# A change to a kernel

A Trainium2 kernel in raw Bass. Each change is traced through the code before it is run; then its result is given, and at the end why.

## The inputs

From the reference program:

~~~python
kernel_name = 'mk_audio_tower_d1_tok_audfeat256_r4_81ca60'
~~~

The reference program's inputs, by name, type and shape:

~~~text
x: float32 [16, 750, 64]
L0_tok_W_in: float32 [2, 64, 64]
L0_tok_b_in: float32 [2, 64]
L0_tok_W_out: float32 [2, 64, 64]
L0_tok_b_out: float32 [2, 64]
L0_tok_core_diag: float32 [64]
L0_tok_conv_filter: float32 [15]
L0_attn_ln_g: float32 [64]
L0_attn_ln_b: float32 [64]
L0_attn_fwd_w_ih: float32 [192, 64]
L0_attn_fwd_w_hh: float32 [192, 64]
L0_attn_fwd_b_ih: float32 [192]
L0_attn_fwd_b_hh: float32 [192]
L0_attn_rev_w_ih: float32 [192, 64]
L0_attn_rev_w_hh: float32 [192, 64]
L0_attn_rev_b_ih: float32 [192]
L0_attn_rev_b_hh: float32 [192]
L0_attn_gate_w: float32 [64, 128]
L0_attn_gate_b: float32 [64]
L0_attn_out_w: float32 [64, 64]
L0_attn_out_b: float32 [64]
L0_ffn_Wq_pk: float32 [64, 512]
L0_ffn_pk_keys: float32 [2, 64, 8, 32]
L0_ffn_Wq: float32 [64, 512]
L0_ffn_keys_table: float32 [32768, 64]
L0_ffn_values_table: float32 [32768, 64]
L0_ffn_Wo: float32 [512, 64]
~~~

## The kernel

This version passes the check below. Parts that the changes do not touch are left out, as marked.

~~~python
from contextlib import ExitStack
import numpy as np
import concourse.bass as bass
from concourse import mybir
ALU = mybir.AluOpType
ACT = mybir.ActivationFunctionType
AX_X = mybir.AxisListType.X
F32 = mybir.dt.float32
U32 = mybir.dt.uint32
B, T_IN, D = 16, 750, 64
TAPS, STRIDE = 15, 2
T = (T_IN - 1) // STRIDE + 1
PAD = TAPS // 2
PAIRS = B // 2
H, K, NK = 8, 16, 64
TT = 125
NT = T // TT
BLK = T_IN // TT
EPS = 1e-5
LOWEST = -3.0e38
# ... lines 21 to 23 left out
for _a in range(K):
    _nb = K // (_a + 1)
    if SEGMENTS and SEGMENTS[-1][2] == _nb:
        SEGMENTS[-1][1] += 1
    else:
# ... lines 29 to 36 stand in the diff
HALF = CHUNKS // 2
STEPS = DH * HALF
PIECE = 8
SLOTS = 4
HEADS = NT * H
FIELDS = [
    ("ident", 128), ("mean", 128), ("vecs", 4 + 3 + TAPS + 3), ("gate_lo", 128), ("gate_hi", 128),
    ("diff_lo", 128), ("diff_hi", 128), ("pick_lo", 128), ("pick_hi", 128), ("outw", 128),
    ("mask8", 8), ("iota", CAND), ("causal", T + TT), ("headoff", GH), ("wq", 512), ("wo", 512),
# ... lines 46 to 50 left out
HALVES = [("pick", CHUNKS * 128), ("iota_keys", NK * K), ("ident", 128), ("rank", K)]
WIDTH = sum(w for _, w in FIELDS)
EARLY_WIDTH = sum(w for _, w in EARLY)
# ... lines 54 to 58 left out
def fields(tensor, names):
    views, at = {}, 0
    for name, width in names:
        views[name] = tensor[:, at:at + width]
        at += width
    return views
def build(nc, x, pack, early, halves, table, dense, minus, out):
    kd = nc.dram_tensor("key_sums", (DH, 68, NK * NK), F32).ap()
    hu = nc.dram_tensor("rows_in", (2, B, D, T), F32).ap()
    with ExitStack() as ctx:
        cst = ctx.enter_context(nc.sbuf_tensor("cst", [128, WIDTH], F32))
        keymat = ctx.enter_context(nc.sbuf_tensor("keymat", [64, 1024], F32))
        ps = ctx.enter_context(nc.psum_tensor("ps", [128, 8, 512], F32))
        col = fields(cst, FIELDS)
        with ExitStack() as until_mix:
            hist = until_mix.enter_context(nc.sbuf_tensor("hist", [128, T, B], F32))
            resall = until_mix.enter_context(nc.sbuf_tensor("resall", [128, PAIRS, T], F32))
            with ExitStack() as until_gru:
                def sb(name, shape):
                    return until_gru.enter_context(nc.sbuf_tensor(name, shape, F32))
                first = sb("early", [128, EARLY_WIDTH])
                core = sb("core", [128, 1])
# ... lines 81 to 88 left out
def token_mixer(nc, x, packs, csts, col, core, steps, resall, ps):
    vec = col["vecs"]
    with ExitStack() as ctx:
        def sb(name, shape):
            return ctx.enter_context(nc.sbuf_tensor(name, shape, F32))
        def sem(name):
            return ctx.enter_context(nc.semaphore(name))
# ... lines 96 to 127 left out
        def _(sp):
            for dst, src in zip(csts, packs):
                sp.dma_start(dst[:], src[:]).then_inc(s_cst, 16)
            with sp.Fori(0, PAIRS // 2) as g:
                for u in range(2):
                    sp.wait_ge(s_tr, g * 2 + (u + 1))
                    for half in range(2):
                        src = x[bass.ds(g * 2 + (u + 8 * half), 1)].rearrange("o (p k) d -> p (o k) d", k=BLK)
                        sp.dma_start(xin[u][:, :, half, :], src).then_inc(s_x[u], 16)
        @block.tensor
        def _(pe):
            pe.wait_ge(s_cst, 32)
            nc.tensor.nop().then_inc(s_tr, 2)
            banks = [ps[:, 4 * u:4 * u + 4, :] for u in range(2)]
            def layer(g, u, k, weight, src):
                for j in range(2):
                    mm = nc.tensor.matmul(banks[u][:, 2 + j, 0:T], weight, src[:, j * T:(j + 1) * T],
                                          start=True, stop=True)
                mm.then_inc(s_mm, 1)
# ... lines 147 to 182 left out
        def _(act):
# ... lines 184 to 186 left out
            with act.Fori(0, PAIRS // 2) as g:
                def tanh(g, u, k, dst):
                    act.wait_ge(s_mm, g * 8 + (2 * k + u + 1))
                    src = ps[:, 4 * u + 2:4 * u + 4, 0:T]
# ... lines 191 to 209 left out
                for u in range(2):
# ... lines 211 to 213 left out
                    nc.scalar.copy(steps[0:64, :, bass.ds(g * 2 + (u + 8), 1)], xn[u][64:128, :].unsqueeze(2)).then_inc(s_put, 1)
# ... lines 215 to 224 left out
        def _(dve):
# ... lines 226 to 229 left out
            nc.vector.nop().then_inc(s_xn, 2)
            nc.vector.nop().then_inc(s_cen, 2)
            nc.vector.nop().then_inc(s_put, 2)
            nc.vector.nop().then_inc(s_put2, 2)
            dve.wait_ge(s_pad, 4)
            with dve.Fori(0, PAIRS // 2) as g:
# ... lines 236 to 258 left out
                for v in range(2):
                    for u in range(2):
                        dve.wait_ge(s_stat, g * 8 + (4 * v + u + 1))
                        src = (hT, nrm)[v][u]
# ... lines 263 to 286 left out
def gru(nc, col, steps, states, ps):
    N = 2 * B
    with ExitStack() as ctx:
        def sb(name, shape):
            return ctx.enter_context(nc.sbuf_tensor(name, shape, F32))
        def sem(name):
            return ctx.enter_context(nc.semaphore(name))
# ... lines 294 to 311 left out
        which = ctx.enter_context(nc.sbuf_tensor("which", [128, N], BF16))
# ... lines 313 to 319 left out
        def run(eng, step):
            step(0, 0, True)
            with eng.Fori(0, rounds) as i:
                for j in range(UNROLL):
                    step(i * UNROLL + (j + 1), (j + 1) % 2, False)
        @block.tensor
        def _(pe):
            def step(s, k, first):
                xs = steps[:, bass.ds(s, 1), :].rearrange("p o b -> p (o b)")
                bank = [ps[0:64, 4 * k + q, 0:N] for q in range(4)]
# ... lines 330 to 347 left out
                nc.tensor.matmul(bank[0], whh[0], hmov[:, 1 - k, :], start=False, stop=True).then_inc(s_r, 1)
                nc.tensor.matmul(bank[2], whh[2], hmov[:, 1 - k, :], start=False, stop=True).then_inc(s_n, 1)
                nc.tensor.matmul(bank[1], whh[1], hmov[:, 1 - k, :], start=False, stop=True).then_inc(s_z, 1)
# ... lines 351 to 353 left out
        def _(act):
            def step(s, k, first):
# ... lines 356 to 363 left out
        def _(dve):
# ... lines 365 to 384 left out
            def step(s, k, first):
# ... lines 386 to 408 left out
def turn_and_fold(nc, col, states, hist, keymat, ps):
    with nc.semaphore("b_key_product") as s_mm, nc.semaphore("b_copied") as s_cp, nc.Block() as block:
        @block.tensor
        def _(pe):
            for k in range(4):
                last = nc.tensor.matmul(ps[0:64, k, 0:256], col["wqpkT"][:, k * 64:(k + 1) * 64],
                                        col["keys"][:, k * 256:(k + 1) * 256], start=True, stop=True)
            last.then_inc(s_mm, 1)
        @block.scalar
        def _(act):
            nc.scalar.copy(hist[0:64], states[:, :, 0:B]).then_inc(s_cp, 1)
            act.wait_ge(s_mm, 1)
            nc.scalar.copy(keymat[:].rearrange("p (k n) -> p k n", k=4), ps[0:64, 0:4, 0:256]).then_inc(s_cp, 1)
# ... lines 422 to 426 left out
def mix(nc, col, hist, resall, keymat, minus, kd, hu, ps):
    vec = col["vecs"]
    with ExitStack() as ctx:
        def sb(name, shape):
            return ctx.enter_context(nc.sbuf_tensor(name, shape, F32))
        def sem(name):
            return ctx.enter_context(nc.semaphore(name))
# ... lines 434 to 441 left out
        s_gp, s_g, s_dp, s_m1, s_m2 = (sem(n) for n in ("m_gate_product", "m_gate", "m_diff_product", "m_gated", "m_mixed"))
# ... lines 443 to 447 left out
        def _(sp):
            for h in range(DH):
                sp.wait_ge(s_k, h + 1)
                sp.dma_start(kd[h, 0:64, :], sums[:, h].rearrange("p a b -> p (a b)")).then_inc(s_st, 16)
                sp.dma_start(kd[h, 64:68, :], minus[h]).then_inc(s_st, 16)
            for p in range(PAIRS):
                sp.wait_ge(s_h, p + 1)
                sp.dma_start(hu[0, p], hh[0:64, p, :]).then_inc(s_st, 16)
                sp.dma_start(hu[0, p + PAIRS], hh[64:128, p, :]).then_inc(s_st, 16)
                sp.wait_ge(s_u, p + 1)
                sp.dma_start(hu[1, p], uu[0:64, p, :]).then_inc(s_st, 16)
                sp.dma_start(hu[1, p + PAIRS], uu[64:128, p, :]).then_inc(s_st, 16)
            sp.wait_ge(s_st, 16 * (2 * DH + 4 * PAIRS))
# ... lines 461 to 468 left out
        def _(pe):
# ... lines 470 to 472 left out
            for i in range(PAIRS + 3):
                if i < PAIRS:
                    if i >= 2:
                        pe.wait_ge(s_g, i - 1)
# ... lines 477 to 480 left out
                    both(3, "pick", i).then_inc(s_dp, 1)
# ... lines 482 to 500 left out
        def _(act):
            for i in range(PAIRS + 3):
                if i < PAIRS:
                    act.wait_ge(s_gp, i + 1)
                    nc.scalar.activation(gate[:, i, :], ps[:, i % 2, 0:T], ACT.Sigmoid,
                                         bias=vec[:, V_GATEB:V_GATEB + 1]).then_inc(s_g, 1)
# ... lines 507 to 520 left out
        def _(dve):
            for i in range(PAIRS + 3):
                if i < PAIRS:
                    dve.wait_ge(s_g, i + 1)
# ... lines 525 to 542 left out
                    dve.wait_ge(s_r, p + 1)
                    dve.wait_ge(s_c, p + 1)
                    nc.vector.tensor_tensor(uu[:, p, :], cen[:, p, :], sd[:, p % 2, :], ALU.mult).then_inc(s_u, 1)
SLICES = [
    ("max_a", 1.1), ("max_b", 1.1), ("where_a", 1.75), ("where_b", 1.45), ("where_c", 1.45),
# ... lines 548 to 566 stand in the diff
    def slot(which, earliest, key):
        at = earliest
        while at in bank[which]:
            at += 1
        bank[which][at] = key
        return at
    for m in range(len(ITEMS)):
        slot(0, SIM_AT[m], ("sim", m))
        slot(1, TURN_AT[m], ("turn_probs", m))
    for h in range(H):
# ... lines 577 to 590 stand in the diff
                        "ready": act.get(("log", c), 0) + 1}.get(name, 0)
            put((name, c), cost, earliest)
            here = dve[name, c]
            if name == "nwhere_c" and c + 1 < NT:
                score.append(max(slot(0, here + 1, ("score", c + 1)), slot(1, here + 1, ("score2", c + 1))))
            if name == "exponents":
# ... lines 597 to 607 stand in the diff
    name, i = key
    front = name in ("score", "score2", "rank", "turn")
    if kind == "prologue":
        return front
    if kind == "epilogue":
        return name in ("sim", "turn_probs") and i < OLD or name == "value" and i in (7, 0, 1, 2, 3)
    if front:
        return kind != "last"
    if kind == "first":
        return not (name in ("sim", "turn_probs") and i < OLD or name == "value" and i in (7, 0, 1, 2, 3))
    return True
def ordinals(units):
    tables = []
    for first in units:
        table = {}
        for kind in ("prologue", "first", "mid", "last", "epilogue"):
            keys = [key for key, at in sorted(first.items(), key=lambda x: x[1]) if present(key, kind)]
            table[kind] = {key: i + 1 for i, key in enumerate(keys)}
        tables.append(table)
    return tables
def attention(nc, cst, keymat, halves, table, dense, kd, hu, out, ps):
    ident = cst["ident"]
    dve_at, act_at, units = places()
# ... lines 631 to 636 stand in the diff
        BF16 = mybir.dt.bfloat16
        def sb(name, shape, dt=F32):
            return ctx.enter_context(nc.sbuf_tensor(name, shape, dt))
        def sem(name):
            return ctx.enter_context(nc.semaphore(name))
        rows = sb("rows", [128, PAIR_ROWS, 2 * D])
        wmat = sb("wmat", [128, NT, PAIR_ROWS, 8])
        idxT = sb("idxT", [128, NT, PAIR_ROWS], U32)
        kvT = sb("kvT", [128, H, T])
        kvg = sb("kvg", [128, GH, T])
        vout = sb("vout", [TT, H, NT, D])
        ktab = sb("ktab", [68, SLOTS, PIECE * 128])
        dtab = sb("dtab", [128, SLOTS, PIECE * 128])
# ... lines 650 to 652 left out
        u_front, u_dense = sb("u_front", [68, T]), sb("u_dense", [68, T])
        h_now = sb("h_now", [64, T])
        rank_front, rank_dense = sb("rank_front", [128, DH, T], BF16), sb("rank_dense", [128, DH, T], BF16)
# ... lines 656 to 658 left out
        topf = sb("topf", [TT, 2, GH, K])
        topb = sb("topb", [TT, 2, DH, K], BF16)
        cs = sb("cs", [TT, H, CAND])
        ci = sb("ci", [TT, GH, CAND])
        fin = sb("fin", [TT, H, K])
        posi = sb("posi", [TT, GH, K], U32)
        posf = sb("posf", [TT, GH, K])
        hot = sb("hot", [TT, 2, K, CAND])
        idxf = sb("idxf", [TT, GH, K])
        idxd = sb("idxd", [TT, 2, GH, K])
        ew = sb("ew", [TT, H, K])
        ewd = sb("ewd", [TT, 2, GH, K])
        esum = sb("esum", [TT, H])
        einv = sb("einv", [TT, GH])
# ... lines 673 to 685 left out
        osb = sb("osb", [TT, NT, D])
        hv = fields(half, HALVES)
        pick = hv["pick"].rearrange("p (c k) -> p c k", c=CHUNKS)
        s_half, s_passed = sem("c_halves_loaded"), sem("c_passed")
        s_row, s_h = sem("c_rows_loaded"), sem("c_residual_loaded")
        s_piece = [sem(f"c_piece_loaded{i}") for i in range(SLOTS)]
        s_cur = sem("c_row_promoted")
        s_X, s_D, s_ex, s_w, s_main, s_acc = (sem(n) for n in ("d_exponent", "d_rank_sum", "d_exp", "d_weight", "d_product", "d_head_copied"))
        s_empty = [sem("c_bank5_emptied"), sem("c_bank6_emptied")]
# ... lines 695 to 697 left out
        s_eq, s_rk = sem("c_rank_ones"), sem("c_rank_product")
        s_fi, s_ft, s_um, s_fT = sem("c_indices_and_weights"), sem("c_turned"), sem("c_max_rows_copied"), sem("c_turned_copied")
        s_g = [sem(f"c_gathered{g}") for g in range(NG)]
        s_rf, s_kg = sem("c_row_slots_used"), sem("c_kv_promoted")
        s_av, s_aq = sem("c_vout_product"), sem("c_q_product")
# ... lines 703 to 721 stand in the diff
            batch(B - 1, "last")
            for p in range(TURN_AT[OLD] + 1):
                step(p, "epilogue", B)
        def nothing(*_):
            pass
        def is_first(f, upto):
            return isinstance(f, int) and f < upto
        def emptied(which, kind, n, key, before=0):
            sz = size[which]
            after_first = sz["prologue"] + sz["first"]
            rank = order[which][kind][key] - before
            if kind == "prologue":
                return rank
            if kind == "first":
                return sz["prologue"] + rank
            if kind == "epilogue":
                return after_first + (B - 2) * sz["mid"] + sz["last"] + rank
            return n * sz["mid"] + (after_first - sz["mid"] + rank)
        def items(at, p, kind):
            return [m for m in range(len(ITEMS)) if at[m] == p and present(("sim", m), kind)]
        def count(n, m):
            return n * len(ITEMS) + (m - OLD)
        def here(which, p, kind):
            return [key for key, at in units[which].items() if at == p and present(key, kind)]
        def settle(eng):
            eng.sem_inc(s_passed, 1)
        @block.sync
        def _(sp):
            def row(b):
                sp.dma_start(u_front[0:64, :], hu[1, bass.ds(b, 1)].rearrange("o d t -> (o d) t")).then_inc(s_row, 16)
            def piece(i):
                h, part = i // 4, slice((i % 4) * PIECE * 128, (i % 4 + 1) * PIECE * 128)
                sp.dma_start(ktab[:, i % SLOTS, :], kd[h, :, part]).then_inc(s_piece[i % SLOTS], 16)
                sp.dma_start(dtab[:, i % SLOTS, :], dense[h, :, part]).then_inc(s_piece[i % SLOTS], 16)
            def store(n):
                sp.wait_ge(s_osb, n)
                dst = out[bass.ds(n - 1, 1)].rearrange("o (c t) d -> t (o c) d", c=NT)
                sp.dma_start(dst, osb[:]).then_inc(s_out, 16)
            def batch(n, kind):
# ... lines 761 to 766 stand in the diff
                        store(n)
                    if not (kind == "last" and i + SLOTS >= 4 * DH):
                        sp.wait_ge(s_main, n * STEPS + 4 * (i + 1))
                        piece((i + SLOTS) % (4 * DH))
            row(0)
            for i in range(SLOTS):
                piece(i)
            batch(0, "first")
            with sp.Fori(0, B - 2) as i:
                batch(i + 1, "mid")
            batch(B - 1, "last")
            store(B)
            sp.wait_ge(s_out, 16 * (B + 1))
        @block.gpsimd
        def _(pool):
            pool.dma_start(half[:], halves[:]).then_inc(s_half, 16)
            with pool.Fori(0, B) as n:
# ... lines 784 to 792 stand in the diff
                            ).then_inc(s_g[g], 16)
        @block.tensor
# ... lines 795 to 801 stand in the diff
                    pe.wait_ge(s_empty[which], emptied(which, kind, n, key, before=1))
            def front(p, kind, b, f0):
                n = b - 1
                for which in range(2):
                    for key in here(which, p, kind):
                        name, c = key
                        f = f0 + c
                        if name == "score":
                            free(0, kind, n, key)
                            pe.wait_ge(s_row, b * 16 + 16)
                            mm(ps[0:TT, 5, :], u_front[0:64, c * TT:(c + 1) * TT], keymat[:, 0:512]).then_inc(s_fs, 1)
                        if name == "score2":
                            free(1, kind, n, key)
                            pe.wait_ge(s_row, b * 16 + 16)
                            mm(ps[0:TT, 6, :], u_front[0:64, c * TT:(c + 1) * TT], keymat[:, 512:1024]).then_inc(s_fs2, 1)
                        if name == "rank":
                            free(1, kind, n, key)
                            pe.wait_ge(s_eq, f + 1)
                            for h in range(DH):
                                for a in range(4):
                                    last = mm(ps[:, 6, h * TT:(h + 1) * TT], eq4[:, h, :, :, a].rearrange("p s k -> p (s k)"),
                                              hv["ident"][0:TT, 0:TT], start=(a == 0), stop=(a == 3))
                            last.then_inc(s_rk, 1)
                        if name == "turn":
                            free(1, kind, n, key)
                            pe.wait_ge(s_fi, f + 1)
                            nc.tensor.transpose(ps[0:68, 6, 0:TT], mz[:], ident[0:TT, 0:TT])
                            nc.tensor.transpose(ps[:, 6, 128:128 + TT], idxd[:].rearrange("p s h k -> p (s h k)"), ident[0:TT, 0:TT])
                            nc.tensor.transpose(ps[:, 6, 256:256 + TT], ewd[:].rearrange("p s h k -> p (s h k)"),
                                                ident[0:TT, 0:TT]).then_inc(s_ft, 1)
            def exponent(n, p):
# ... lines 833 to 851 stand in the diff
                if p % HALF == 0:
                    pe.wait_ge(s_acc, n * DH + (p // HALF + 1))
                for j in range(2):
                    at = (p % 4) * 2 + j
# ... lines 856 to 874 stand in the diff
                    pe.wait_ge(s_acc, n * DH + 1)
                elif h >= GH:
                    pe.wait_ge(s_acc, n * DH + (h - GH + 2))
                else:
                    pe.wait_ge(s_kg, n)
            def query(h, kind, n):
                free(0, kind, n, ("query", h))
                settle(pe)
                mm(ps[0:64, 5, 0:T], cst["wq"][0:64, h * D:(h + 1) * D], u_dense[0:64, :]).then_inc(s_aq, 1)
            def value(h, kind, n):
                free(0, kind, n, ("value", h))
                kv_ready(h, n)
                for c in range(NT):
                    last = mm(ps[0:TT, 5, c * D:(c + 1) * D], kvT[64:128, h, c * TT:(c + 1) * TT],
                              cst["wo"][64:128, h * D:(h + 1) * D])
                last.then_inc(s_av, 1)
            def sim(m, kind, n):
                h, c = ITEMS[m]
                free(0, kind, n, ("sim", m))
                kv_ready(h, n)
                mm(ps[0:TT, 5, 0:(c + 1) * TT], qt[:, h, c * TT:(c + 1) * TT], kvT[0:64, h, 0:(c + 1) * TT]).then_inc(s_s, 1)
            def turn_probs(m, kind, n):
                h, c = ITEMS[m]
                free(1, kind, n, ("turn_probs", m))
                pe.wait_ge(s_dg, count(n, m) + 1)
                for j in range(c + 1):
                    last = mm(ps[0:TT, 6, j * TT:(j + 1) * TT], prob[:, m % 2, j * TT:(j + 1) * TT], dg[:, m % 2, :])
                last.then_inc(s_tp, 1)
            def weigh(m, kind, n):
                h, c = ITEMS[m]
                pe.wait_ge(s_empty[1], emptied(1, kind, n, ("turn_probs", m)))
                if c == 0:
                    pe.wait_ge(s_empty[0], emptied(0, kind, n, ("value", h)))
                if m == OLD:
                    pe.wait_ge(s_h, n * 16 + 16)
                    if kind != "first":
                        pe.wait_ge(s_osb, n)
                    mm(ps[0:TT, 7, 0:NT * D], cst["causal"][0:64, 0:TT], cst["wq"][0:64, 0:NT * D], start=True, stop=False)
                    for j in range(NT):
                        mm(ps[0:TT, 7, j * D:(j + 1) * D], h_now[:, j * TT:(j + 1) * TT], ident[0:64, 0:D], start=False, stop=False)
                for j in range(c + 1):
                    last = mm(ps[0:TT, 7, c * D:(c + 1) * D], probT[:, m % 2, j * TT:(j + 1) * TT], vout[:, h, j, :],
# ... lines 917 to 933 stand in the diff
                    if name == "query":
                        query(i, kind, n)
                    if name == "value":
                        value(i, kind, n)
                    if name == "turn_probs":
                        turn_probs(i, kind, n)
                    if name == "eat":
# ... lines 941 to 949 stand in the diff
                n = b - 1
                flat = sc[:].rearrange("p g k -> p (g k)")
                for key in here(0, p - 1, kind) + here(1, p - 1, kind):
                    name, c = key
                    f = f0 + c
                    if name == "score":
# ... lines 956 to 958 left out
                        nc.scalar.copy(flat[:, 0:512], ps[0:TT, 5, :]).then_inc(s_empty[0], 1)
                    if name == "score2":
# ... lines 961 to 963 left out
                        nc.scalar.copy(flat[:, 512:1024], ps[0:TT, 6, :]).then_inc(s_empty[1], 1)
                    if name == "rank":
                        act.wait_ge(s_rk, f + 1)
                        nc.scalar.copy(rank_front[:, :, c * TT:(c + 1) * TT],
                                       ps[:, 6, 0:DH * TT].rearrange("p (h t) -> p h t", h=DH)).then_inc(s_empty[1], 1)
                    if name == "turn":
                        act.wait_ge(s_ft, f + 1)
                        nc.scalar.copy(u_front[64:68, c * TT:(c + 1) * TT], ps[64:68, 6, 0:TT]).then_inc(s_um, 1)
                for c in range(NT):
# ... lines 973 to 976 left out
                    if act_at["log", c] == p:
                        act.wait_ge(s_es, f + 1)
                        nc.scalar.activation(lnz[:], esum[:, GH:H], ACT.Ln).then_inc(s_ln, 1)
            def promote(b, kind):
# ... lines 981 to 1007 stand in the diff
            def value(h, n):
                act.wait_ge(s_av, n * H + (value_order[h] - 4))
                nc.scalar.copy(vout[:, h].rearrange("p c d -> p (c d)"), ps[0:TT, 5, 0:NT * D]).then_inc(s_empty[0], 1)
            def softmax(m, kind, n):
                J = (ITEMS[m][1] + 1) * TT
                act.wait_ge(s_empty[0], emptied(0, kind, n, ("sim", m)))
                if not (kind == "first" and m < OLD + 2):
# ... lines 1015 to 1020 left out
            def turn_probs(m, n):
                J = (ITEMS[m][1] + 1) * TT
                act.wait_ge(s_tp, count(n, m) + 1)
                nc.scalar.copy(probT[:, m % 2, 0:J], ps[0:TT, 6, 0:J]).then_inc(s_empty[1], 1)
            def step(p, kind, n):
                if kind != "epilogue":
                    exponentials(n, p)
                if p % HALF == 1 and not (kind == "first" and p == 1) and not (kind == "epilogue" and p > 1):
                    dense_head(p // HALF - 1, n)
                for m in items(TURN_AT, p, kind):
                    scaled_identity(m, n)
                for m in items(SIM_AT, p - 2, kind):
                    softmax(m, kind, n)
                for name, i in here(0, p - 1, kind) + here(1, p - 1, kind):
# ... lines 1035 to 1039 left out
                        turn_probs(i, n)
                    if name == "eat":
                        gathered(i, n)
                if p == TURN_AT[OLD - 1] + 2 and kind != "first":
                    act.wait_ge(s_o, n)
# ... lines 1045 to 1053 stand in the diff
            nc.vector.nop().then_inc(s_out, 16)
            nc.vector.memset(mz[:], 0.0)
            dve.wait_ge(s_half, 16)
            nc.vector.tensor_copy(wgt[:, :, 0, :], hv["rank"][0:TT].unsqueeze(1).broadcast_to([TT, DH, K])).then_inc(s_fd, 1)
            LINKS = 42
            links = [0]
            def front(p, kind, b, f0):
                n = b - 1
                for c in range(NT):
# ... lines 1063 to 1068 left out
                    def best8(values, best, groups, half, linked_after):
                        for g in groups:
                            last = nc.vector.max(best[:, g, 8 * half:8 * half + 8], values[:, g, :])
                        if linked_after:
                            link(last)
                    def where8(values, best, where, groups, half):
                        for g in groups:
                            last = nc.vector.max_index(where[:, g, 8 * half:8 * half + 8], best[:, g, 8 * half:8 * half + 8],
                                                       values[:, g, :])
                        return last
                    def strike8(values, best, groups, half):
                        for g in groups:
                            last = nc.vector.match_replace(values[:, g, :], best[:, g, 8 * half:8 * half + 8], values[:, g, :], LOWEST)
                        return last
                    def add_lists(src, dst, heads, a0, a1):
                        at = 0
                        for a, na, nb in SEGMENTS:
                            o = dst[:, :, at:at + na * nb]
# ... lines 1087 to 1095 left out
                            last = nc.vector.tensor_tensor(o, x0, x1, ALU.add)
                            at += na * nb
                        return last
                    now = {name for name, _ in SLICES if dve_at[name, c] == p}
                    for name, _ in SLICES:
                        if name not in now:
                            continue
                        if name == "max_a":
                            links[0] = 0
                            dve.wait_ge(s_empty[0], emptied(0, kind, n, ("score", c)))
                            dve.wait_ge(s_empty[1], emptied(1, kind, n, ("score2", c)))
# ... lines 1107 to 1138 left out
                        if name == "lists":
# ... lines 1140 to 1142 left out
                            link(nc.vector.tensor_copy(topb[:], sides[:, :, GH:H, :]))
                            dve.wait_ge(s_fd, f * LINKS + links[0])
                            nc.vector.tensor_tensor(topf[:, 0], topf[:, 0],
                                                    cst["headoff"][0:TT].unsqueeze(2).broadcast_to([TT, GH, K]), ALU.add)
# ... lines 1147 to 1149 left out
                        if name == "cand_rows":
                            linked()
                            link(add_lists(topf, ci, GH, topf[:, 0], topf[:, 1]))
# ... lines 1153 to 1156 left out
                        if name == "best_where":
                            linked()
                            settle(dve)
                            where8(cs, fin, posi, range(GH), 0)
# ... lines 1161 to 1166 left out
                        if name == "best_last":
                            linked()
                            settle(dve)
                            where8(cs, fin, posi, range(GH), 1)
                            link(strike8(cs, fin, range(GH, H), 1))
                        if name == "exponents":
# ... lines 1173 to 1175 left out
                            link(nc.vector.tensor_scalar(sel[:], cs[:, GH:H, :], LOWEST, None, ALU.is_equal))
                        if name == "counts":
# ... lines 1178 to 1181 left out
                            for at, width in ((24, 5), (29, 4), (33, 3)):
                                linked()
                                link(nc.vector.tensor_tensor(sel[:, :, 0:width], sel[:, :, 0:width], sel[:, :, at:at + width], ALU.add))
                            linked()
                            link(nc.vector.tensor_tensor(sel[:, :, 0:2], sel[:, :, 0:2], more[:, :, 0:2], ALU.add))
                            linked()
# ... lines 1188 to 1195 stand in the diff
                            link(nc.vector.tensor_tensor(eq[:], topb[:, :, h, :].unsqueeze(2).broadcast_to([TT, 2, NK, K]),
                                                         hv["iota_keys"][0:TT].rearrange("p (k a) -> p k a", a=K).unsqueeze(1).broadcast_to([TT, 2, NK, K]),
# ... lines 1198 to 1203 stand in the diff
                            if h == 0 and not is_first(f, 1):
                                dve.wait_ge(s_rk, f)
                            folded = nc.vector.tensor_tensor(eq4[:, h], eq[:, :, :, 0:4], eq[:, :, :, 4:8], ALU.add)
                            if h == DH - 1:
                                folded.then_inc(s_eq, 1)
                            else:
                                link(folded)
                        if name == "weights":
# ... lines 1212 to 1214 left out
                            link(nc.vector.reciprocal(einv[:], esum[:, 0:GH]))
                            linked()
                            link(nc.vector.tensor_tensor(ewd[:], ew[:, 0:GH, :].unsqueeze(1).broadcast_to([TT, 2, GH, K]),
                                                         einv[:].unsqueeze(1).unsqueeze(3).broadcast_to([TT, 2, GH, K]), ALU.mult))
# ... lines 1219 to 1233 left out
                        if name == "ready":
                            linked()
                            nc.vector.tensor_copy(idxd[:], idxf[:].unsqueeze(1).broadcast_to([TT, 2, GH, K]))
                            dve.wait_ge(s_ln, f + 1)
                            assert links[0] == LINKS, links[0]
                            nc.vector.tensor_tensor(mz[:, 64:68], fin[:, GH:H, 0], lnz[:], ALU.add).then_inc(s_fi, 1)
# ... lines 1240 to 1246 stand in the diff
                        for lo, at in ((0, 256), (64, 256 + last)):
                            done = nc.vector.tensor_tensor(
                                wmat[lo:lo + 64, c], ps[lo:lo + 64, 6, at:at + PAIR_ROWS].unsqueeze(2).broadcast_to([64, PAIR_ROWS, 8]),
                                cst["mask8"][lo:lo + 64].unsqueeze(1).broadcast_to([64, PAIR_ROWS, 8]), ALU.mult)
                        done.then_inc(s_empty[1], 1)
            def weight(n, p):
                dve.wait_ge(s_D, n * STEPS + (p + 1))
                dve.wait_ge(s_ex, n * STEPS + (p + 1))
                nc.vector.scalar_tensor_tensor(w[:, p % 2, :, :], ps[:, 2:4, 0:T], float(K), ex[:, p % 2, :, :],
                                               ALU.is_gt, ALU.mult).then_inc(s_w, 1)
            def mask(m, kind, n):
# ... lines 1258 to 1260 left out
                if not (kind == "first" and m < OLD + 2):
                    dve.wait_ge(s_e, count(n, m) - 1)
                settle(dve)
                nc.vector.tensor_tensor_reduce(sm[:, m % 2, 0:J], ps[0:TT, 5, 0:J], cst["causal"][0:TT, T - c * TT:T + TT],
                                               1.0, HIGHEST, ALU.add, ALU.min, mx[:, 0, m:m + 1]).then_inc(s_empty[0], 1)
            def invert(m, n):
                dve.wait_ge(s_e, count(n, m) + 1)
                nc.vector.reciprocal(mx[:, 2, m:m + 1], mx[:, 1, m:m + 1]).then_inc(s_ri, 1)
            def step(p, kind, n):
                if kind != "epilogue":
                    weight(n, p)
                for m in items(SIM_AT, p - 3, kind):
# ... lines 1273 to 1279 stand in the diff
    pack, early, halves, minus = pack_constants(inputs)
    rows = np.concatenate([inputs["L0_ffn_keys_table"], inputs["L0_ffn_values_table"]], axis=1)
    dense = rows[GH * NK * NK:].reshape(DH, CHUNKS, 128, 2 * D).transpose(0, 2, 1, 3).reshape(DH, 128, CHUNKS * 2 * D)
    arrays = {"x_dram": np.ascontiguousarray(inputs["x"]), "pack_dram": pack, "early_dram": early, "halves_dram": halves,
              "table_dram": np.ascontiguousarray(rows[:GH * NK * NK]), "dense_dram": np.ascontiguousarray(dense),
              "minus_dram": minus}
    nc = Bacc("TRN2", target_bir_lowering=False, num_devices=1)
    args = [nc.dram_tensor(name, a.shape, mybir.dt.from_np(a.dtype), kind="ExternalInput").ap()
            for name, a in arrays.items()]
# ... lines 1289 to 1292 left out
def pack_constants(inputs):
    w = {k[3:]: np.asarray(v) for k, v in inputs.items() if k != "x"}
# ... lines 1295 to 1319 left out
    for side in ("ih", "hh"):
        f["w" + side] = np.concatenate([w[f"attn_fwd_w_{side}"].T, w[f"attn_rev_w_{side}"].T])
        rows = np.zeros((128, 192), np.float32)
        for i in (0, 32, 64):
            rows[i], rows[i + 1] = w[f"attn_fwd_b_{side}"], w[f"attn_rev_b_{side}"]
# ... lines 1325 to 1347 left out
    at = np.arange(128)
    pick = np.zeros((128, CHUNKS, 128), np.float32)
# ... lines 1350 to 1365 left out
~~~

## The check

Each version is built for the chip and then run in the instruction-level simulator with its race detector on. The run must end, and the outputs must be finite and agree with the reference within bounds. A version can fail by a data race, a semaphore race, a deadlock, NaN or inf, wrong values, a read of memory that it has not written, or a refusal by the build. The simulator fills memory that was never written with NaN and refuses most reads of bytes that still belong to an earlier tile.

## Change 1, to the kernel above

~~~diff
--- before.py
+++ after.py
@@ -29,8 +29,9 @@
         SEGMENTS.append([_a, 1, _nb])
 CAND = sum(na * nb for _, na, nb in SEGMENTS)
 PAIR_ROWS = (TT + 1) // 2
-GROUP = 9
-NG = PAIR_ROWS // GROUP
+GROUP = 5
+NG = -(-PAIR_ROWS // GROUP)
+GROUPS = [range(g * GROUP, min((g + 1) * GROUP, PAIR_ROWS)) for g in range(NG)]
 GH = 4
 DH = H - GH
 CHUNKS = NK * NK // 128
@@ -548,19 +549,19 @@
     ("strike_a", 1.75), ("strike_b", 1.45), ("strike_c", 1.45), ("next_a", 1.1), ("next_b", 1.1),
     ("nwhere_a", 1.75), ("nwhere_b", 1.45), ("nwhere_c", 1.45), ("lists", 1.3), ("cand", 1.5), ("cand_rows", 1.3),
     ("best", 1.1), ("best_where", 1.2), ("best_strike", 2.3), ("best_next", 1.1), ("best_last", 2.3),
-    ("exponents", 0.8), ("counts", 2.2), ("rank_0", 3.2), ("weights", 1.0), ("rank_1", 3.2), ("rank_2", 3.2), ("rank_3", 3.2),
+    ("exponents", 0.8), ("counts", 2.2), ("rank_0a", 2.2), ("rank_0b", 1.0), ("weights", 1.0), ("rank_1a", 2.2), ("rank_1b", 1.0), ("rank_2a", 2.2), ("rank_2b", 1.0), ("rank_3a", 2.2), ("rank_3b", 1.0),
     ("hot_0a", 1.85), ("hot_0b", 1.85), ("hot_0c", 1.9), ("hot_1a", 1.85), ("hot_1b", 1.85), ("hot_1c", 1.9),
     ("ready", 0.6),
 ]
-SHARE = 3.3
+SHARE = 3.55
 ITEMS = [(h, c) for h in (7, 0, 1, 2, 3, 4, 5, 6) for c in range(NT)]
 OLD = 5 * NT
 SIM_AT = [2 + m * 7 // 3 for m in range(len(ITEMS))]
 TURN_AT = [at + 4 for at in SIM_AT]
 QUERY_AT = {4: 12, 5: 16, 6: 20, 7: 24, 0: 44, 1: 46, 2: 48, 3: 50}
 VALUE_AT = {h: SIM_AT[3 * k] + 1 for k, h in enumerate((7, 0, 1, 2, 3, 4, 5, 6))}
-MEALS = [range(g, min(g + 2, NG)) for g in range(0, NG, 2)]
-EAT_AT = [u * 5 for u in range(NT * len(MEALS))]
+EAT_AT = [u * 56 // (NT * NG) for u in range(NT * NG)]
+AHEAD = 4
 def places():
     dve, act, bank = {}, {}, ({}, {})
     spent = 0.0
@@ -577,14 +578,12 @@
         slot(0, VALUE_AT[h], ("value", h))
     for h in range(H):
         slot(0, QUERY_AT[h], ("query", h))
-    for u in range(NT * len(MEALS)):
-        slot(1, EAT_AT[u], ("eat", u))
     def put(key, cost, earliest):
         nonlocal spent
         spent = max(spent, SHARE * earliest)
         dve[key] = int(spent / SHARE)
         spent += cost
-    score = [max(slot(0, 0, ("score", 0)), slot(1, 0, ("score2", 0)))]
+    score = [max(slot(0, AHEAD, ("score", 0)), slot(1, AHEAD, ("score2", 0)))]
     for c in range(NT):
         for name, cost in SLICES:
             earliest = {"max_a": score[c] + 2, "weights": act.get(("exp", c), 0) + 1,
@@ -597,11 +596,16 @@
                 act["exp", c] = here + 1
             if name == "weights":
                 act["log", c] = here + 1
-            if name == "rank_3":
+            if name == "rank_3b":
                 slot(1, here + 1, ("rank", c))
             if name == "ready":
                 dve["turned", c] = slot(1, here + 1, ("turn", c)) + 1
                 spent += 1.3
+    for u in range(NT * NG):
+        at = EAT_AT[u]
+        while at in bank[0] and at in bank[1]:
+            at += 1
+        slot(1 if at not in bank[1] else 0, at, ("eat", u))
     units = [{key: at for at, key in sorted(bank[which].items())} for which in range(2)]
     return dve, act, units
 def present(key, kind):
@@ -631,6 +635,8 @@
     order = ordinals(units)
     size = [{kind: len(table[kind]) for kind in table} for table in order]
     assert max(dve_at.values()) < STEPS and max(max(first.values()) for first in units) < STEPS - 1
+    assert all(units[1]["turn", c] >= max(at for first in units for (name, u), at in first.items() if name == "eat" and u // NG == c)
+               for c in range(NT))
     query_order = {h: i for i, h in enumerate(sorted(range(H), key=lambda h: units[0]["query", h]))}
     value_order = {h: i for i, h in enumerate(sorted(range(H), key=lambda h: units[0]["value", h]))}
     with ExitStack() as ctx:
@@ -703,19 +709,17 @@
         s_s, s_e, s_ri, s_dg, s_tp = (sem(n) for n in ("c_sim", "c_exp", "c_sum_inverted", "c_scaled_identity", "c_probs_turned"))
         s_o, s_osb, s_out = sem("c_out_summed"), sem("c_out_copied"), sem("c_out_stored")
         block = ctx.enter_context(nc.Block())
-        def run(eng, front, promote, begin, step, finish):
+        def run(eng, front, promote, begin, step):
             for p in range(STEPS):
                 front(p, "prologue", 0, 0)
-            promote(0, "prologue")
+            begin(0, "prologue")
             def batch(n, kind):
-                begin(n)
                 for p in range(STEPS):
                     step(p, kind, n)
+                    if p == 1:
+                        promote(n, "prologue" if kind == "first" else "mid")
                     if kind != "last":
                         front(p, kind, n + 1, n * NT + NT)
-                finish(n)
-                if kind != "last":
-                    promote(n + 1, kind)
             batch(0, "first")
             with eng.Fori(0, B - 2) as i:
                 batch(i + 1, "mid")
@@ -761,6 +765,7 @@
                 sp.wait_ge(s_cur, n + 1)
                 sp.dma_start(h_now[:], hu[0, bass.ds(n, 1)].rearrange("o d t -> (o d) t")).then_inc(s_h, 16)
                 if kind != "last":
+                    sp.wait_ge(s_X, n * STEPS + AHEAD)
                     row(n + 1)
                 for i in range(4 * DH):
                     if i == 11 and kind != "first":
@@ -784,9 +789,9 @@
                 for c in range(NT):
                     pool.wait_ge(s_fT, n * NT + (c + 1))
                     for g in range(NG):
-                        pool.wait_ge(s_rf, n * (NT * len(MEALS)) + (c * len(MEALS) + g // 2 + 1))
+                        pool.wait_ge(s_rf, n * (NT * NG) + (c * NG + g + 1))
                         settle(pool)
-                        for t in range(g * GROUP, (g + 1) * GROUP):
+                        for t in GROUPS[g]:
                             nc.gpsimd.indirect_dma_start(
                                 out=rows[:, t, :], out_offset=None, in_=table[:, :],
                                 in_offset=bass.IndirectOffsetOnAxis(ap=idxT[:, c, t:t + 1], axis=0),
@@ -795,7 +800,7 @@
         def _(pe):
             def mm(out_, lhsT, rhs, start=True, stop=True):
                 return nc.tensor.matmul(out_, lhsT, rhs, start=start, stop=stop)
-            nc.tensor.nop().then_inc(s_rf, len(MEALS))
+            nc.tensor.nop().then_inc(s_rf, NG)
             pe.wait_ge(s_half, 16)
             def free(which, kind, n, key):
                 if not (kind == "prologue" and order[which][kind][key] == 1):
@@ -833,19 +838,21 @@
                 i = p // 4
                 if p % 4 == 0:
                     pe.wait_ge(s_piece[i % SLOTS], n * (32 * DH) + 32 * (i // SLOTS + 1))
-                if p == 0:
+                if p == AHEAD:
                     pe.wait_ge(s_cur, n + 1)
-                else:
+                if not (isinstance(n, int) and n == 0 and p == 0):
                     pe.wait_ge(s_ex, n * STEPS + p)
+                u = u_front if p < AHEAD else u_dense
                 for j in range(2):
                     at = (p % 4) * 2 + j
-                    last = mm(ps[:, j, 0:T], ktab[:, i % SLOTS, at * 128:(at + 1) * 128], u_dense[:, :])
+                    last = mm(ps[:, j, 0:T], ktab[:, i % SLOTS, at * 128:(at + 1) * 128], u[:, :])
                 last.then_inc(s_X, 1)
             def ranks(n, p):
-                if p > 0:
+                if not (isinstance(n, int) and n == 0 and p == 0):
                     pe.wait_ge(s_w, n * STEPS + p)
+                rank = rank_front if p < AHEAD else rank_dense
                 for j in range(2):
-                    last = mm(ps[:, 2 + j, 0:T], pick[:, (p % HALF) * 2 + j, :], rank_dense[:, p // HALF, :])
+                    last = mm(ps[:, 2 + j, 0:T], pick[:, (p % HALF) * 2 + j, :], rank[:, p // HALF, :])
                 last.then_inc(s_D, 1)
             def product(n, p):
                 pe.wait_ge(s_w, n * STEPS + (p + 1))
@@ -856,19 +863,16 @@
                     last = mm(ps[:, 4, 0:T], dtab[:, (p // 4) % SLOTS, at * 128:(at + 1) * 128], w[:, p % 2, j, :],
                               start=(p % HALF == 0 and j == 0), stop=(p % HALF == HALF - 1 and j == 1))
                 last.then_inc(s_main, 1)
-            def begin(n):
-                exponent(n, 0)
-                ranks(n, 0)
             def gathered(u, kind, n):
-                c, groups = u // len(MEALS), MEALS[u % len(MEALS)]
-                free(1, kind, n, ("eat", u))
-                if u % len(MEALS) == 0:
+                c, g = u // NG, u % NG
+                which = 0 if ("eat", u) in units[0] else 1
+                free(which, kind, n, ("eat", u))
+                if g == 0:
                     pe.wait_ge(s_fT, n * NT + (c + 1))
-                for g in groups:
-                    pe.wait_ge(s_g[g], n * (NT * 16 * GROUP) + (c + 1) * (16 * GROUP))
-                    for t in range(g * GROUP, (g + 1) * GROUP):
-                        at = (t - groups[0] * GROUP) * 8
-                        last = mm(ps[:, 6, at:at + 8], rows[:, t, :], wmat[:, c, t, :])
+                share = 16 * len(GROUPS[g])
+                pe.wait_ge(s_g[g], n * (NT * share) + (c + 1) * share)
+                for i, t in enumerate(GROUPS[g]):
+                    last = mm(ps[:, 5 + which, i * 8:(i + 1) * 8], rows[:, t, :], wmat[:, c, t, :])
                 last.then_inc(s_rf, 1)
             def kv_ready(h, n):
                 if h == H - 1:
@@ -917,17 +921,27 @@
                               start=False, stop=(m == OLD - 1 and j == c))
                 if m == OLD - 1:
                     last.then_inc(s_o, 1)
-            def begin(n):
-                exponent(n, 0)
-                ranks(n, 0)
+            def ready(b, kind):
+                pe.wait_ge(s_row, b * 16 + 16)
+                pe.wait_ge(s_um, b * NT + NT)
+                pe.wait_ge(s_empty[1], emptied(1, kind, b - 1, ("rank", NT - 1)))
+            def begin(b, kind):
+                ready(b, kind)
+                exponent(b, 0)
+                ranks(b, 0)
             def step(p, kind, n):
-                if kind != "epilogue":
-                    if p + 1 < STEPS:
-                        exponent(n, p + 1)
-                    if p >= 1:
-                        product(n, p - 1)
-                    if p + 1 < STEPS:
-                        ranks(n, p + 1)
+                following = (n, p + 1) if p + 1 < STEPS else (n + 1, 0)
+                dense = kind != "epilogue" and not (kind == "last" and p + 1 == STEPS)
+                if dense:
+                    if p + 1 == STEPS:
+                        ready(n + 1, kind)
+                    exponent(*following)
+                if p >= 1 and kind != "epilogue":
+                    product(n, p - 1)
+                if p == 0 and kind != "first":
+                    product(n - 1, STEPS - 1)
+                if dense:
+                    ranks(*following)
                 for name, i in here(0, p, kind) + here(1, p, kind):
                     if name == "sim":
                         sim(i, kind, n)
@@ -941,9 +955,7 @@
                         gathered(i, kind, n)
                 for m in items(TURN_AT, p - 1, kind):
                     weigh(m, kind, n)
-            def finish(n):
-                product(n, STEPS - 1)
-            run(pe, front, nothing, begin, step, finish)
+            run(pe, front, nothing, begin, step)
         @block.scalar
         def _(act):
             def front(p, kind, b, f0):
@@ -981,27 +993,26 @@
                 act.wait_ge(s_row, b * 16 + 16)
                 act.wait_ge(s_empty[1], emptied(1, kind, b - 1, ("rank", NT - 1)))
                 act.wait_ge(s_um, b * NT + NT)
-                if kind != "prologue":
-                    act.wait_ge(s_D, b * STEPS)
                 nc.scalar.copy(u_dense[:], u_front[:])
                 nc.scalar.copy(rank_dense[:], rank_front[:]).then_inc(s_cur, 1)
             def exponentials(n, p):
                 act.wait_ge(s_X, n * STEPS + (p + 1))
-                if p >= 2:
+                if not (isinstance(n, int) and n == 0 and p < 2):
                     act.wait_ge(s_w, n * STEPS + (p - 1))
                 nc.scalar.activation(ex[:, p % 2, :, :], ps[:, 0:2, 0:T], ACT.Exp).then_inc(s_ex, 1)
             def dense_head(h, n):
                 act.wait_ge(s_main, n * STEPS + HALF * (h + 1) if h >= 0 else n * STEPS)
                 nc.scalar.copy(kvT[:, GH + h % DH, :], ps[:, 4, 0:T]).then_inc(s_acc, 1)
             def gathered(u, n):
-                c, groups = u // len(MEALS), MEALS[u % len(MEALS)]
-                act.wait_ge(s_rf, n * (NT * len(MEALS)) + (u + len(MEALS) + 1))
-                t0, t1 = groups[0] * GROUP, (groups[-1] + 1) * GROUP
-                src = ps[:, 6, 0:(t1 - t0) * 8].rearrange("p (t s h) -> p s h t", s=2, h=GH)
+                c, g = u // NG, u % NG
+                which = 0 if ("eat", u) in units[0] else 1
+                act.wait_ge(s_rf, n * (NT * NG) + (u + NG + 1))
+                t0, t1 = GROUPS[g][0], GROUPS[g][-1] + 1
+                src = ps[:, 5 + which, 0:(t1 - t0) * 8].rearrange("p (t s h) -> p s h t", s=2, h=GH)
                 skip = 1 if t0 == 0 else 0
                 at = c * TT + PAIR_ROWS - 1
                 nc.scalar.copy(kvg[:, :, c * TT + t0:c * TT + t1], src[:, 0])
-                nc.scalar.copy(kvg[:, :, at + t0 + skip:at + t1], src[:, 1, :, skip:]).then_inc(s_empty[1], 1)
+                nc.scalar.copy(kvg[:, :, at + t0 + skip:at + t1], src[:, 1, :, skip:]).then_inc(s_empty[which], 1)
             def query(h, n):
                 act.wait_ge(s_aq, n * H + (query_order[h] + 1))
                 nc.scalar.mul(qt[:, h, :], ps[0:64, 5, 0:T], -(D ** -0.5)).then_inc(s_empty[0], 1)
@@ -1045,9 +1056,11 @@
                     act.wait_ge(s_out, n * 16)
                     nc.scalar.copy(osb[:].rearrange("p c d -> p (c d)"), ps[0:TT, 7, 0:NT * D]).then_inc(s_osb, 1)
                 if p == STEPS - 2:
-                    act.wait_ge(s_empty[1], emptied(1, kind, n, ("eat", NT * len(MEALS) - 1)))
+                    for which in range(2):
+                        meals = [key for key in units[which] if key[0] == "eat"]
+                        act.wait_ge(s_empty[which], emptied(which, kind, n, max(meals, key=lambda key: units[which][key])))
                     nc.scalar.copy(kvT[:, 0:GH, :], kvg[:]).then_inc(s_kg, 1)
-            run(act, front, promote, nothing, step, nothing)
+            run(act, front, promote, nothing, step)
         @block.vector
         def _(dve):
             nc.vector.nop().then_inc(s_acc, 1)
@@ -1188,8 +1201,8 @@
                             link(nc.vector.tensor_tensor(sel[:, :, 0:1], sel[:, :, 0:1], more[:, :, 2:3], ALU.add))
                             linked()
                             link(nc.vector.tensor_copy(wgt[:, :, 1, :], sel[:, :, 0:K]))
-                        if name[:5] == "rank_":
-                            h = int(name[5:])
+                        if name[:5] == "rank_" and name[6] == "a":
+                            h = int(name[5])
                             linked()
                             if h == 0 and not is_first(f, 1):
                                 dve.wait_ge(s_eq, f)
@@ -1198,6 +1211,8 @@
                                                          ALU.is_equal))
                             linked()
                             link(nc.vector.tensor_tensor(eq[:], eq[:], wgt[:, h].unsqueeze(2).broadcast_to([TT, 2, NK, K]), ALU.mult))
+                        if name[:5] == "rank_" and name[6] == "b":
+                            h = int(name[5])
                             linked()
                             link(nc.vector.tensor_tensor(eq[:, :, :, 0:8], eq[:, :, :, 0:8], eq[:, :, :, 8:16], ALU.add))
                             linked()
@@ -1240,7 +1255,7 @@
                     if dve_at["turned", c] == p:
                         dve.wait_ge(s_um, f + 1)
                         if not is_first(f, NT):
-                            dve.wait_ge(s_rf, f * len(MEALS) - len(MEALS))
+                            dve.wait_ge(s_rf, f * NG - NG)
                         last = TT - PAIR_ROWS
                         nc.vector.tensor_copy(idxT[0:64, c, :], ps[0:64, 6, 128:128 + PAIR_ROWS])
                         nc.vector.tensor_copy(idxT[64:128, c, :], ps[64:128, 6, 128 + last:128 + TT]).then_inc(s_fT, 1)
@@ -1273,7 +1288,7 @@
                     invert(m, n)
                 for m in items(SIM_AT, p - 1, kind):
                     mask(m, kind, n)
-            run(dve, front, nothing, nothing, step, nothing)
+            run(dve, front, nothing, nothing, step)
 def kernel(**inputs):
     from concourse.bacc import Bacc
     from concourse.bass_utils import run_bass_kernel_spmd
~~~

### Trace

1. Hunks in order.
- `GROUP` 9→5, `NG` by ceiling, new `GROUPS`; sizes `s_g`.
- `rank_h` split into a/b; `SHARE` 3.55; `MEALS` removed; new `EAT_AT`; `AHEAD = 4`.
- `places`: first scores at slot 4; eats placed last, in bank 6 or bank 5.
- New assert on `turn` against eats.
- `run`: `promote` moves to after step 1; `finish` goes; `begin` runs once.
- SP: wait on `s_X` before `row(n + 1)`.
- Pool: `s_rf` count, `GROUPS[g]`.
- PE: `s_rf` preload `NG`; `exponent` and `ranks` read `u_front`, `rank_front` for p<4; `s_cur` wait at p=4; `gathered` per group; `ready`; pipelined `step`.
- ACT: `promote` loses its `s_D` wait; `s_w` wait in `exponentials`; `gathered`; `s_kg` copy waits both banks.
- DVE: a/b split; `s_rf` count in `turned`.

2. Shapes. `PAIR_ROWS` = 63, `NG` = 13, last group t=60..62. `EAT_AT[u] = u*56//39`, 0 to 54. `CHUNKS` 32, `HALF` 16, `STEPS` 64. Five rows write 40 fp32 columns, inside one bank. SBUF does not grow. Thirteen `s_g` semaphores replace seven; the total sits in left-out lines.

3. Gather counts. Batch n, chunk c adds `16*len(GROUPS[g])` to `s_g[g]`; PE waits `(3n+c+1)*share`. Can later gathers fill that count early? Pool waits `s_rf >= 39n+13c+g+1`; with preload 13 that is eat number 39n+13(c-1)+g complete, the previous reader of the same rows. Only one round per group is in flight. ACT waits `39n+u+14`, eat u itself. DVE waits `13f-13` with f=3(n+1)+c: 39n+13c+26 = preload plus eats through 39n+13c+12, all of chunk c. All counts agree.

4. Schedule assert. `SIM_AT` = 2,4,6,9,…,55, `TURN_AT` four later. Slot 4 of bank 0 holds sim 1, `value 0` takes 10, so `score 0` lands at 5; `score2 0` at 4. `max_a` starts at slot 7, `spent` 24.85. The slices sum to about 61.75, plus 1.3 for `turned`, about 18 slots a chunk; the next score is slotted early after `nwhere_c`. Ready 0 falls near slot 23, ready 1 near 40, ready 2 near 57, turn 2 near 58, turned near 59. Both bounds of the first assert hold. Eats: bank 1 holds 24 turns, 9 front items; bank 0 holds 24 sims, 16 value and query, 3 scores: 76 of 128 places, 39 eats fit in the rest. Chunk 0 eats (nominal 0–17) have free places at 0,1,2,3,5,7,9,11,14,16,18,19 (bank 1), 0,1,7,8,15 (bank 0), so they finish before 24. Chunk 1 nominal end 35 against about 43; chunk 2 nominal 54 against about 58, with banks nearly free after 56. The build should accept.

5. Reads of `u_front` by `exponent` for p<4. Writers: `row(b)` for partitions 0:64, ACT copy with `s_um` for 64:68. `ready` waits `s_row >= 16b+16` and `s_um >= 3b+3`. `rank_front` is covered by the `s_empty[1]` wait on `("rank", 2)`; for `ready(n+1, kind)` the arguments are (kind, n), the same as the front of that batch. Reads are ordered after writes.

6. Overwrite of `u_front[0:64]`. SP waits `s_cur >= n+1` (promote done) and `s_X >= 64n+4`, i.e. `exponent(n,3)` complete. `s_cur` rides on the second copy, after the `u_front` copy on ACT's FIFO, unchanged in form. Overwrite of rows 64:68 and `rank_front` by ACT waits `s_ft` and `s_rk`, incremented by PE matmuls issued after `ranks(n,3)`; the Trainium skill's PSUM page states that matmuls complete in program order. Closed.

7. `promote` without `s_D`: ACT writes `u_dense`, `rank_dense` after `step(1)`. Earlier readers: `exponent(n-1,63)`, `ranks(n-1,63)`, queries of batch n-1. `exponentials(n,1)` waits `s_X >= 64n+2`, i.e. `exponent(n,1)`. PE order: step 62 holds `ranks(n-1,63)`, step 63 `exponent(n,0)`, step 0 `exponent(n,1)`. All readers precede it in PE order, so the wait covers them. New readers: `exponent(n,4)` waits `s_cur`; `ranks(n,4)` and queries from slot 12 follow on PE.

8. `promote`'s own wait. It passes `"prologue" if kind == "first" else "mid"`. n=0: `emptied(1,"prologue",-1,…)` = rank, right. n≥2: `emptied(1,"mid",n-1,…)`, and batch n-1 was mid, right, including n=15. n=1: the front of batch 1 ran in kind "first", but the formula uses "mid" with n-1=0: `after_first - sz["mid"] + rank_mid` = prologue + first − mid + rank_mid. True value: prologue + rank_first. "first" drops from bank 1 the 15 `turn_probs` with i<OLD, at slots up to `TURN_AT[14]` = 38; `("rank",2)` sits near slot 55, after all of them. So rank_mid − rank_first = 15 = mid − first, and the values are equal.

9. Cross-batch dense pipeline. `exponent(n+1,0)` waits `s_ex >= 64(n+1)`, freeing banks 0:2. `ranks(n+1,0)` waits `s_w >= 64(n+1)`; `weight(n,63)` needs `ranks(n,63)` (step 62) and `exponentials(n,63)`. No cycle. `exponentials(n,0)` waits `s_w >= 64n-1`, `weight(n-1,62)`, the last reader of `ex[:,0]`. `weight(n,0)` writes `w[:,0]` after `s_D >= 64n+1`; `ranks(n,0)` follows `product(n-1,62)` on PE. `weight(n,1)` writes `w[:,1]` after `ranks(n,1)`, which follows `product(n-1,63)` in step 0. The epilogue's step 0 runs `product(15,63)`; `dense_head(-1)` waits `s_main >= 64n`. `s_main` ordering is unchanged.

10. Pieces. `exponent(n+1,0)` needs piece 0, loaded by SP at i=12 after `s_main >= 64n+52`. Pieces for i=15 wait `64n+64`, met in step 0 of n+1, needing only slot 0's piece. SP then waits `s_cur`, met after ACT step 1, and `s_X >= +4`, needing slot 0 only. `exponent(n+1,4)` needs piece 1, issued earlier. Piece 4 follows `row`; `score2` at slot 4 waits `s_row`, available by then. The `s_piece` value 128n+32(i//4+1) holds with symbolic n+1. No deadlock.

11. `h_now` load after `s_cur >= n+1`: previous reader `weigh(OLD)` of batch n-1 precedes `exponent(n,1)`, covered as in step 7.

12. `ready` at step 63 waits `s_um`, given by ACT front at turn 2 + 1, near 59, at most 63 by the assert; ACT reaches it needing only `exponent(n,63)` from PE step 62. Satisfiable.

13. Eats in bank 5. `free(0,…)` and `s_empty[0]` pair through `units[0]`; both engines dispatch over `here(0)+here(1)`. Who increments `s_empty` in rank order? Bank 0 items emptied at slot+1 by ACT or DVE, each gated by PE's `free`, so increments are serial. The `kvT[:, 0:GH]` copy at p=62 waits the last eat of each bank; both banks hold eats (slot 4 and others overflow). The `s_kg` copy's readers, values 0–3 and sims, sit early in the batch, and the last eat's `s_rf` follows them on PE. The `kvg` rewrite at step 1 follows that copy on ACT; the explicit ordering is the `s_X` wait of `exponentials` at p=1, since PE's `exponent` behind it waited for an `s_ex` increment that ACT made after the copy.

14. Rank split: b begins with `linked()`, link count unchanged, `LINKS` holds; `eq` is reused by `rank_1a` after `linked()`.

15. Weighing. No certain fault was found; the assert margin is narrow but estimated to hold. The riskiest new access is `promote` writing `rank_dense` without `s_D`, closed by `act.wait_ge(s_X, n * STEPS + (p + 1))` at p=1. The version is expected to pass.

Verdict before the run: it passes the check (chance of passing: 66 in 100).

### Result

The version failed with a data race.

~~~text
RaceCondition: Single-core race (core 0)
WRITE(rows) without proper synchronization with prior op READ(rows) which is PE instruction #4108, but this WRITE is only synchronized with PE instructions through #4107. The current op is SDMA packets on SWDGE queue 0 (qPoolDynamic) engines 0,1,2,3,4,5,6,7,8,9,10,11,12,13,14,15 (#84 on engine 0).
Prior Instruction I-3545 :  PE Matmult wait:S[c_gathered4]>=80 out=[dt.float32@ps_set+3072:[[4096, 128], [1, 8]]] in=[dt.float32@wmat_set+160:[[1512, 128], [1, 8]], dt.float32@rows_set+2560:[[8064, 128], [1, 128]]] start_tensor_calc=True stop_tensor_calc=True tile_size=(128, 128) tile_position=(0, 0) 
Current Instruction I-2926 :  PL DMACopy out=[dt.float32@rows_set+2560:[[8064, 128], [1, 128]]] in=[dt.float32@table_dram_set:[[128, 16384], [1, 128]], dt.uint32@idxT_set+83:[[189, 128], [1, 1]], R[Pool_last_index_2924]] queue=qPoolDynamic mode=Copy oob_is_err=True cce_op=AluOpType.bypass single_packet=False ant_dge_precooked=False  update:S[c_gathered4]+=16
~~~

## Trying a fix

The message has the gather into `rows` row 20 (2560/128), chunk 1 (`idxT` offset 83 = 63+20), overwriting what PE's eat 4 of chunk 0 (`c_gathered4` >= 80) still reads. Pool waits `s_rf` >= 13+4+1 = 18: the preload and five eats, assumed to be 0 to 4. `EAT_AT` gives eats 4 and 5 slots 5 and 7. Slots 5 and 6 are full, so eat 4 takes slot 7 in bank 1, eat 5 slot 7 in bank 0. PE runs `here(0, p, kind) + here(1, p, kind)`: eat 5 first, and its increment makes 18. The change's `slot(1 if at not in bank[1] else 0, ...)` sets this off. Eats must be issued in number order; filling bank 0 first supplies that for every `s_rf` count, Pool's, ACT's and DVE's, without touching dispatch.

~~~diff
--- before.py
+++ after.py
@@ -606,5 +606,5 @@
         while at in bank[0] and at in bank[1]:
             at += 1
-        slot(1 if at not in bank[1] else 0, at, ("eat", u))
+        slot(0 if at not in bank[0] else 1, at, ("eat", u))
     units = [{key: at for at, key in sorted(bank[which].items())} for which in range(2)]
     return dve, act, units
~~~

Two eats in one slot now stand in bank 0, then bank 1, the order PE and ACT dispatch them, so `s_rf` counts eats by number. Every eat keeps its slot, so the assert on `turn` is unaffected; only banks and ranks move, and `emptied` recomputes those. The risk is a bank 0 eat reading `wmat` without a bank 1 wait, but earlier bank 1 items wait past that turn. A fault hidden at a later batch boundary remains possible. Chance of passing: 76 in 100.

The patched version passed the check.

The run confirms that the racing gather is ordered and that the bank swap brings no fault that the check sees; the patched version was not run on a chip. The patch cures the fault: eats sharing a slot are issued in number order. It gives up no part of the change, and eats still use both banks. No other place needs mending for this slip, since the other `s_rf` waits rely on the same order.

## Why change 1 failed

`s_rf` counts finished eats, and `pool.wait_ge(s_rf, n * (NT * NG) + (c * NG + g + 1))` names the right reader only if PE issues eats in order of `u`; this rule comes from the code. Before the change `slot(1, EAT_AT[u], ("eat", u))` gave each eat its own rising slot in one bank.

On a chip nothing orders the DMA after that matmul, so wrong rows could be read (not run).

The trace in hindsight. Step 3 went wrong: "with preload 13 that is eat number 39n+13(c-1)+g complete, the previous reader of the same rows." It assumed that the order of the `s_rf` increments is the order of `u`, which the change no longer ensured. "Only one round per group is in flight" rests on the same assumption, so "All counts agree" is false.

Step 4 listed slot 7 as free in both banks but never placed the eats one by one; six trips of the placement loop show the clash. Step 4's sum of the slice costs is also off (the printed `SLICES` add to 59.05, not about 61.75), which has no bearing on the race.

Step 13 noted the dispatch over `here(0)+here(1)` and tested it only for `s_empty`, not for `s_rf`. Its "slot 4 and others overflow" is false as a reason: eat 3, nominally at slot 4, lands in bank 1 at slot 5, and the first eat in bank 0 of the failing version is eat 5. Step 15 then ranked the `promote` write as the riskiest access and expected a pass; the fault lay in Pool's gather into `rows`.

To carry over. When a change spreads work items over two schedule tables while one counting semaphore stands for "item u is done", run the placement by hand and check that the engine issues the items in index order, above all where two share a slot.
